# First version of a fused pre-norm decoder layer (causal self-attention, cross-attention, top-2 expert FFN) with hand-placed semaphores across five engines

A Trainium2 kernel in raw Bass, reviewed for correctness before it was run.

## The reference

~~~python
import numpy as np
import jax
import jax.numpy as jnp
def _softmax(x, axis=-1):
    return jax.nn.softmax(x, axis=axis)
def _gelu(x):
    return jax.nn.gelu(x, approximate=True)
def _silu(x):
    return jax.nn.silu(x)
def _sigmoid(x):
    return jax.nn.sigmoid(x)
def _layernorm(x, axis=-1, eps=1e-05):
    m = jnp.mean(x, axis=axis, keepdims=True)
    v = jnp.var(x, axis=axis, keepdims=True)
    return (x - m) / jnp.sqrt(v + eps)
def _scatter_add(tgt, idx, src, axis=0):
    return tgt.at[idx].add(src)
def _segment_sum(src, seg, n):
    return jax.ops.segment_sum(src, seg, n)
kernel_name = 'mk_decoder_preln_d1_seqx_r8_bd9082'
def setup_inputs(seed: int=0):
    np.random.seed(seed)
    _w = jnp.asarray
    def _rec_inputs():
        import jax
        import jax.numpy as jnp
        _rk = jax.random.key(seed)
        x = 7.22e-05 + 1 * jax.random.normal(jax.random.fold_in(_rk, 1), (2, 512, 128), jnp.float32)
        _lenS = 512 - jax.random.randint(jax.random.fold_in(_rk, 7), (2,), 0, max(1, 512 // 4) + 1, jnp.int32)
        _lenS2 = 77 - jax.random.randint(jax.random.fold_in(_rk, 8), (2,), 0, max(1, 77 // 4) + 1, jnp.int32)
        _ctx_1024P = jax.random.normal(jax.random.fold_in(_rk, 11), (2, 16, 128), jnp.float32)
        _ctx_1024c = jax.random.dirichlet(jax.random.fold_in(_rk, 511), 0.3 * jnp.ones((16,), jnp.float32), (2, 77))
        _ctx_1024t = jnp.einsum('bsk,bkd->bsd', _ctx_1024c, _ctx_1024P)
        _ctx_1024t = _ctx_1024t * jax.lax.rsqrt(jnp.mean(jnp.square(_ctx_1024t)) + 1e-12) * 0.953939
        ctx_1024 = 4.13588e-05 + 0.999923 * (_ctx_1024t + 0.3 * jax.random.normal(jax.random.fold_in(_rk, 611), (2, 77, 128), jnp.float32))
        return (x, ctx_1024)
    x, ctx_1024 = _rec_inputs()
    def _L0_attn_setup():
        import jax, jax.numpy as jnp
        import numpy as np
        EMB, KDIM, B, S = (128, 64, 8, 256)
        key = jax.random.key(seed)
        kx, kq, kk, kv1, kv2 = jax.random.split(key, 5)
        def xavier(k, shape):
            fan_in, fan_out = shape
            lim = (6.0 / (fan_in + fan_out)) ** 0.5
            return jax.random.uniform(k, shape, jnp.float32, -lim, lim)
        return {'x': jax.random.normal(kx, (B, S, EMB), jnp.float32), 'w_q': xavier(kq, (EMB, KDIM)), 'w_k': xavier(kk, (EMB, KDIM)), 'w_v1': xavier(kv1, (EMB, KDIM)), 'w_v2': xavier(kv2, (KDIM, EMB))}
    _L0_attn_all = _L0_attn_setup()
    _L0_attn_in = {k: v for k, v in _L0_attn_all.items() if k in ('w_q', 'w_k', 'w_v1', 'w_v2')}
    del _L0_attn_all
    def _L0_xattn_setup():
        import jax, jax.numpy as jnp
        import numpy as np
        N_EMBD = 128
        COND = 128
        N_HEAD = 16
        B, N, NTOK = (4, 256, 256)
        key = jax.random.key(seed)
        ks = jax.random.split(key, 10)
        s = 0.02
        return {'x': jax.random.normal(ks[0], (B, N, N_EMBD), jnp.float32), 'encoder_output': jax.random.normal(ks[1], (B, NTOK, COND), jnp.float32), 'Wq': jax.random.normal(ks[2], (N_EMBD, N_EMBD), jnp.float32) * s, 'bq': jnp.zeros((N_EMBD,), jnp.float32), 'Wk': jax.random.normal(ks[3], (N_EMBD, COND), jnp.float32) * s, 'bk': jnp.zeros((N_EMBD,), jnp.float32), 'Wv': jax.random.normal(ks[4], (N_EMBD, COND), jnp.float32) * s, 'bv': jnp.zeros((N_EMBD,), jnp.float32), 'Wp': jax.random.normal(ks[5], (N_EMBD, N_EMBD), jnp.float32) * s, 'bp': jnp.zeros((N_EMBD,), jnp.float32)}
    _L0_xattn_all = _L0_xattn_setup()
    _L0_xattn_in = {k: v for k, v in _L0_xattn_all.items() if k in ('Wq', 'bq', 'Wk', 'bk', 'Wv', 'bv', 'Wp', 'bp')}
    del _L0_xattn_all
    def _L0_ffn_setup():
        import jax, jax.numpy as jnp
        import numpy as np
        B, F, D, H, E, K = (4, 256, 128, 256, 8, 2)
        key = jax.random.key(seed)
        ks = jax.random.split(key, 9)
        sc = lambda k, shape, fan_in: jax.random.normal(k, shape, jnp.float32) * fan_in ** (-0.5)
        return {'x': jax.random.normal(ks[0], (B, F, D), jnp.float32), 'rw1': sc(ks[1], (D, D), D), 'rb1': jnp.zeros((D,), jnp.float32), 'rw2': sc(ks[2], (D, E), D), 'rb2': jnp.zeros((E,), jnp.float32), 'ew1': sc(ks[3], (E, D, H), D), 'eb1': jnp.zeros((E, H), jnp.float32), 'ew2': sc(ks[4], (E, H, D), H), 'eb2': jnp.zeros((E, D), jnp.float32)}
    _L0_ffn_all = _L0_ffn_setup()
    _L0_ffn_in = {k: v for k, v in _L0_ffn_all.items() if k in ('rw1', 'rb1', 'rw2', 'rb2', 'ew1', 'eb1', 'ew2', 'eb2')}
    del _L0_ffn_all
    return {'x': x, 'ctx_1024': ctx_1024, 'L0_attn_w_q': _L0_attn_in['w_q'], 'L0_attn_w_k': _L0_attn_in['w_k'], 'L0_attn_w_v1': _L0_attn_in['w_v1'], 'L0_attn_w_v2': _L0_attn_in['w_v2'], 'L0_xattn_Wq': _L0_xattn_in['Wq'], 'L0_xattn_bq': _L0_xattn_in['bq'], 'L0_xattn_Wk': _L0_xattn_in['Wk'], 'L0_xattn_bk': _L0_xattn_in['bk'], 'L0_xattn_Wv': _L0_xattn_in['Wv'], 'L0_xattn_bv': _L0_xattn_in['bv'], 'L0_xattn_Wp': _L0_xattn_in['Wp'], 'L0_xattn_bp': _L0_xattn_in['bp'], 'L0_ffn_rw1': _L0_ffn_in['rw1'], 'L0_ffn_rb1': _L0_ffn_in['rb1'], 'L0_ffn_rw2': _L0_ffn_in['rw2'], 'L0_ffn_rb2': _L0_ffn_in['rb2'], 'L0_ffn_ew1': _L0_ffn_in['ew1'], 'L0_ffn_eb1': _L0_ffn_in['eb1'], 'L0_ffn_ew2': _L0_ffn_in['ew2'], 'L0_ffn_eb2': _L0_ffn_in['eb2']}
def reference(x, ctx_1024, L0_attn_w_q, L0_attn_w_k, L0_attn_w_v1, L0_attn_w_v2, L0_xattn_Wq, L0_xattn_bq, L0_xattn_Wk, L0_xattn_bk, L0_xattn_Wv, L0_xattn_bv, L0_xattn_Wp, L0_xattn_bp, L0_ffn_rw1, L0_ffn_rb1, L0_ffn_rw2, L0_ffn_rb2, L0_ffn_ew1, L0_ffn_eb1, L0_ffn_ew2, L0_ffn_eb2):
    import jax
    import jax.numpy as jnp
    def _L0_attn_ref(x, w_q, w_k, w_v1, w_v2):
        import jax, jax.numpy as jnp
        import numpy as np
        EMB, KDIM, B, S = (128, 64, 8, 256)
        seq = x.shape[1]
        queries = jnp.einsum('bse,ek->bsk', x, w_q)
        keys = jnp.einsum('bse,ek->bsk', x, w_k)
        scale = w_q.shape[1] ** (-0.5)
        scores = jnp.einsum('bqk,bsk->bqs', queries, keys) * scale
        causal = jnp.tril(jnp.ones((seq, seq), dtype=bool))
        scores = jnp.where(causal[None, :, :], scores, -jnp.inf)
        attn = jax.nn.softmax(scores, axis=-1)
        values = jnp.einsum('bsk,ke->bse', jnp.einsum('bse,ek->bsk', x, w_v1), w_v2)
        return jnp.einsum('bqs,bse->bqe', attn, values)
    def _L0_xattn_ref(x, encoder_output, Wq, bq, Wk, bk, Wv, bv, Wp, bp):
        import jax, jax.numpy as jnp
        import numpy as np
        N_EMBD = 128
        COND = 128
        N_HEAD = 16
        B, N, NTOK = (4, 256, 256)
        Bx, Nx, C = x.shape
        H = N_HEAD
        D = C // H
        q = (x @ Wq.T + bq).reshape(Bx, Nx, H, D)
        k = (encoder_output @ Wk.T + bk).reshape(Bx, -1, H, D)
        v = (encoder_output @ Wv.T + bv).reshape(Bx, -1, H, D)
        scale = 1.0 / jnp.sqrt(jnp.asarray(D, x.dtype))
        att = jnp.einsum('bnhd,bthd->bhnt', q, k) * scale
        att = jax.nn.softmax(att, axis=-1)
        y = jnp.einsum('bhnt,bthd->bnhd', att, v).reshape(Bx, Nx, C)
        y = y @ Wp.T + bp
        return y
    def _L0_ffn_ref(x, rw1, rb1, rw2, rb2, ew1, eb1, ew2, eb2):
        import jax, jax.numpy as jnp
        import numpy as np
        B, F, D, H, E, K = (4, 256, 128, 256, 8, 2)
        b, f, d = x.shape
        t = x.reshape(b * f, d)
        logits = jax.nn.silu(t @ rw1 + rb1) @ rw2 + rb2
        vals, idx = jax.lax.top_k(logits, K)
        rows = jnp.arange(t.shape[0])[:, None]
        masked = jnp.full_like(logits, -jnp.inf).at[rows, idx].set(vals)
        w = jax.nn.softmax(masked, axis=1)
        eh = jax.nn.silu(jnp.einsum('td,edh->teh', t, ew1) + eb1[None])
        eo = jnp.einsum('teh,ehd->ted', eh, ew2) + eb2[None]
        y = t + jnp.einsum('te,ted->td', w, eo)
        return y.reshape(b, f, d)
    x = x + _L0_attn_ref(_layernorm(x, axis=-1), L0_attn_w_q, L0_attn_w_k, L0_attn_w_v1, L0_attn_w_v2)
    x = x + _L0_xattn_ref(_layernorm(x, axis=-1), ctx_1024, L0_xattn_Wq, L0_xattn_bq, L0_xattn_Wk, L0_xattn_bk, L0_xattn_Wv, L0_xattn_bv, L0_xattn_Wp, L0_xattn_bp)
    x = x + _L0_ffn_ref(_layernorm(x, axis=-1), L0_ffn_rw1, L0_ffn_rb1, L0_ffn_rw2, L0_ffn_rb2, L0_ffn_ew1, L0_ffn_eb1, L0_ffn_ew2, L0_ffn_eb2)
    return x
_drawn_inputs = setup_inputs
def setup_inputs(seed=0):
    import zlib
    import numpy as np
    out = dict(_drawn_inputs(seed))
    spreads = {'L0_xattn_bq': (0.0, 0.8),
     'L0_xattn_bk': (0.0, 0.8),
     'L0_xattn_bv': (0.0, 0.1),
     'L0_xattn_bp': (0.0, 0.1),
     'L0_ffn_rb1': (0.0, 0.1),
     'L0_ffn_rb2': (0.0, 0.1),
     'L0_ffn_eb1': (0.0, 0.38),
     'L0_ffn_eb2': (0.0, 0.1)}
    factors = {'L0_xattn_Wq': 8.0, 'L0_xattn_Wk': 8.0}
    for name, (base, spread) in spreads.items():
        noise = np.random.default_rng([zlib.crc32(name.encode()), seed]).standard_normal(out[name].shape)
        drawn = base * np.exp(spread * noise) if base else spread * noise
        out[name] = jnp.asarray(drawn.astype(out[name].dtype))
    for name, factor in factors.items():
        out[name] = (out[name] * factor).astype(out[name].dtype)
    return out
~~~

## The kernel

A first version; none has passed the check yet.

The kernel runs the whole decoder layer in one launch, with every activation resident in SBUF and eight PSUM banks shared by hand between the three stages. Self-attention folds the query/key and value/output weights into two 128x128 products. Cross-attention packs four heads per matmul using block-diagonal keys and values. The cross-attention scores, the first expert layer and the routing-weight broadcast use float32r matmuls on high/low splits to keep near-fp32 accuracy. Per-stage semaphores let PE, ACT, DVE and Pool overlap across heads, experts and the two batches.

~~~python
import concourse.bass as bass
from concourse import mybir
B, S, D = 2, 512, 128
P = 128
NT = S // P
KD = 64
TC = 77
NH, HD = 16, 8
HG = 4
NG = NH // HG
GR = HG * HD
REPS = 3
QR = REPS * GR
MR = 2 * HG
GK = HG * TC
NC = 3
CR = -(-GK // NC)
CROWS = [min(CR, GK - c * CR) for c in range(NC)]
NE, FH, TOPK = 8, 256, 2
FC = FH // P
NU = NE * FC
EPS = 1e-5
MASKED = -3.0e38
NZ = 3
NS = 4
C_ID, C_CAUSAL, C_HMASK, C_VMASK, C_IOTA = 0, 128, 256, 260, 272
C_END = 280
X_WQ, X_WK, X_WV, X_WP = 0, 384, 768, 896
X_BQ, X_BV, X_BP, X_END = 1024, 1028, 1156, 1284
F_RW1, F_RW2, F_RB1, F_EB1, F_RB2, F_END = 0, 128, 136, 137, 153, 161
def decoder_block(nc, x, ctx, consts, self_w, cross_w, bk_row, ffn_w, eb2, ew1, ew2, out):
    f32, f32r, bf16, u32, i32 = (mybir.dt.float32, mybir.dt.float32r, mybir.dt.bfloat16,
                                 mybir.dt.uint32, mybir.dt.int32)
    ALU, ACT, AX = mybir.AluOpType, mybir.ActivationFunctionType, mybir.AxisListType
    def sb(name, shape, dt=f32):
        return nc.alloc_sbuf_tensor(name, shape, dt)
    def sem(name):
        return nc.alloc_semaphore(name)
    def r(ap):
        return ap.bitcast(f32r)
    x_sb = sb("x_sb", [P, B * NT, D])
    cst = sb("cst", [P, C_END])
    ident = cst[:, C_ID:C_ID + P]
    ident_b = sb("ident_b", [P, P], bf16)
    causal_b = sb("causal_b", [P, P], bf16)
    selfw = sb("selfw", [KD, 4 * P])
    crossw = sb("crossw", [P, X_END])
    bkrow = sb("bkrow", [1, NG * QR + TC])
    ffnw = sb("ffnw", [P, F_END])
    eb2_sb = sb("eb2_sb", [NE, D])
    ctx_sb = sb("ctx_sb", [TC, B, D])
    w1_sb = sb("w1_sb", [P, NE, FH])
    w2_sb = sb("w2_sb", [P, NE, FC, D])
    w1_hi = sb("w1_hi", [P, NE, FH])
    w1_lo = sb("w1_lo", [P, NE, FH])
    stats = sb("stats", [P, 3, B, NT, 6])
    meanvar = sb("meanvar", [P, 3, B, NT, 2])
    rs_v = sb("rs_v", [P, 3, B, NT])
    rs_i = sb("rs_i", [P, 3, B, NT], i32)
    rs_y = sb("rs_y", [P, 3, B, 4, NT], i32)
    rs_t = sb("rs_t", [P, 3, B, 6, NT])
    xn = sb("xn", [P, 3, NT, D])
    a_sb = sb("a_sb", [P, P])
    w12 = sb("w12", [P, P])
    xT = [sb(f"xT{b}", [P, S]) for b in range(B)]
    gT = [sb(f"gT{b}", [P, S]) for b in range(B)]
    val = [sb(f"val{b}", [P, NT, D]) for b in range(B)]
    negmax = sb("negmax", [P, B, NT])
    rowsum = sb("rowsum", [P, B, NT])
    rowinv = sb("rowinv", [P, B, NT])
    prob = [sb(f"prob{i}", [P, S]) for i in range(NT)]
    probT = [sb(f"probT{i}", [P, S]) for i in range(NT)]
    x1 = sb("x1", [P, B * NT, D])
    x1b = sb("x1b", [P, B * NT, D])
    ctxT = sb("ctxT", [P, B, HG, TC])
    k_split = [sb(f"k_split{b}", [QR + MR, NG, TC]) for b in range(B)]
    k_diag = [sb(f"k_diag{b}", [QR + MR, NG, GK]) for b in range(B)]
    v_rows = [sb(f"v_rows{b}", [CR, NC, D]) for b in range(B)]
    v_diag = [sb(f"v_diag{b}", [CR, NC, D]) for b in range(B)]
    ones_diag = sb("ones_diag", [CR, NC, GR])
    q_split = [[sb(f"q_split{b}_{j}", [QR + MR, S]) for j in range(NG)] for b in range(B)]
    max2 = sb("max2", [P, B, NG, NT, HG])
    max2_split = sb("max2_split", [P, B, NG, NT, MR])
    prob2 = [sb(f"prob2_{n}", [CR, S]) for n in range(NG * NC)]
    den_sb = sb("den_sb", [P, S])
    num_sb = sb("num_sb", [P, S])
    den_inv = sb("den_inv", [P, B, NT, NH])
    den_inv8 = sb("den_inv8", [P, NT, NH, HD])
    yT = sb("yT", [P, S])
    x2 = sb("x2", [P, B * NT, D])
    res = sb("res", [P, B * NT, D])
    tT = sb("tT", [P, S])
    tT_hi = [sb(f"tT_hi{b}", [P, S]) for b in range(B)]
    tT_lo = [sb(f"tT_lo{b}", [P, S]) for b in range(B)]
    routT = sb("routT", [P, S])
    logits = sb("logits", [P, B, NT, NE])
    top8 = sb("top8", [P, B, NT, 8])
    top8_at = sb("top8_at", [P, B, NT, 8], u32)
    top_at = sb("top_at", [P, B, NT, TOPK])
    gap = sb("gap", [P, B, NT])
    gap_tanh = sb("gap_tanh", [P, B, NT])
    w_top = sb("w_top", [P, B, TOPK, NT])
    w_hot = sb("w_hot", [P, B, TOPK, NT, NE])
    w_part = sb("w_part", [P, B, TOPK, NT, NE])
    w_all = sb("w_all", [P, B, NT, NE])
    wT = sb("wT", [NE, S])
    wT_split = sb("wT_split", [32 + NE, S])
    pick_f = sb("pick_f", [32 + NE, NE, P])
    pick = sb("pick", [32 + NE, NE, P])
    hid, hidw = prob, probT
    y_sb = sb("y_sb", [P, S])
    out_sb = sb("out_sb", [P, B * NT, D])
    bank = [nc.alloc_psum_tensor(f"bank{n}", [P, 512], f32) for n in range(8)]
    d_x = [sem(f"d_x{b}") for b in range(B)]
    d_const, d_self, d_ctx, d_cross, d_bk, d_ffn, d_eb2, d_ew1, d_ew2, d_out = (
        sem(n) for n in ("d_const", "d_self", "d_ctx", "d_cross", "d_bk", "d_ffn", "d_eb2", "d_ew1",
                         "d_ew2", "d_out"))
    names = ("dve_step pool_step mask_ready aw_mm aw_ready ln_ready "
             "xT_mm xT_ready g_mm g_ready v_mm v_ready s_mm s_max p_ready pT_mm pT_ready o_mm x1_ready "
             "ctxT_mm ctxT_ready k_mm k_hi k_lo k_ready v2_mm v2_rows v2_ready ones_ready "
             "q_mm q_hi q_lo s2_mm s2_max m_split m_mm m_ready st_mm p2_ready pv_mm "
             "den_ready num_ready dT_mm dinv_ready rT_mm yT_ready wp_mm x1b_ready x2_ready "
             "res_ready tT_full tT_hi_ready tT_lo_ready hid_mm rout_ready lg_mm gap_ready tanh_ready "
             "w_ready wT_mm wT_full wT_hi wT_lo pick_ready w1s_ready wb_mm z_mm silu_ready hidw_ready "
             "e_mm y_ready yo_mm out_ready").split()
    q = {n: sem(n) for n in names}
    (dve_step, pool_step, mask_ready, aw_mm, aw_ready, ln_ready,
     xT_mm, xT_ready, g_mm, g_ready, v_mm, v_ready, s_mm, s_max, p_ready, pT_mm, pT_ready, o_mm, x1_ready,
     ctxT_mm, ctxT_ready, k_mm, k_hi, k_lo, k_ready, v2_mm, v2_rows, v2_ready, ones_ready,
     q_mm, q_hi, q_lo, s2_mm, s2_max, m_split, m_mm, m_ready, st_mm, p2_ready, pv_mm,
     den_ready, num_ready, dT_mm, dinv_ready, rT_mm, yT_ready, wp_mm, x1b_ready, x2_ready,
     res_ready, tT_full, tT_hi_ready, tT_lo_ready, hid_mm, rout_ready, lg_mm, gap_ready, tanh_ready,
     w_ready, wT_mm, wT_full, wT_hi, wT_lo, pick_ready, w1s_ready, wb_mm, z_mm, silu_ready, hidw_ready,
     e_mm, y_ready, yo_mm, out_ready) = (q[n] for n in names)
    LN_SEQ = [(0, 0), (0, 1), (1, 0), (1, 1), (2, 0), (2, 1)]
    def ln_count(stage, b):
        return LN_SEQ.index((stage, b)) + 1
    x_rows = x.rearrange("b (t p) d -> p (b t) d", p=P)
    out_rows = out.rearrange("b (t p) d -> p (b t) d", p=P)
    def rows(b):
        return slice(b * NT, (b + 1) * NT)
    with nc.Block() as block:
        @block.sync
        def _(sp):
            sp.dma_start(x_sb[:, rows(0), :], x_rows[:, rows(0), :]).then_inc(d_x[0], 16)
            sp.dma_start(cst[:, :], consts).then_inc(d_const, 16)
            sp.dma_start(x_sb[:, rows(1), :], x_rows[:, rows(1), :]).then_inc(d_x[1], 16)
            sp.dma_start(w1_sb[:, :, :], ew1.rearrange("e d h -> d e h")).then_inc(d_ew1, 16)
            sp.dma_start(ffnw[:, :], ffn_w).then_inc(d_ffn, 16)
            sp.dma_start(eb2_sb[:, :], eb2).then_inc(d_eb2, 16)
            for b in range(B):
                sp.wait_ge(out_ready, b + 1)
                sp.dma_start(out_rows[:, rows(b), :], out_sb[:, rows(b), :]).then_inc(d_out, 16)
            sp.wait_ge(d_out, 16 * B)
        @block.gpsimd
        def _(pool):
            steps = [0]
            def link(ins):
                steps[0] += 1
                ins.then_inc(pool_step, 1)
                pool.wait_ge(pool_step, steps[0])
            g = nc.gpsimd
            for b in range(B):
                link(g.memset(k_split[b][QR:QR + MR, :, :], 1.0))
            link(g.memset(wT_split[:, :], 0.0))
            link(g.memset(pick_f[:, :, :], 0.0))
            pool.wait_ge(d_const, 16)
            g.tensor_copy(ident_b[:, :], ident).then_inc(mask_ready, 1)
            g.tensor_copy(causal_b[:, :], cst[:, C_CAUSAL:C_CAUSAL + P]).then_inc(mask_ready, 1)
            for base in (0, -32):
                link(g.affine_select(out=pick_f[:, :, :], in_=pick_f[:, :, :], compare_op=ALU.not_equal,
                                     fill=1.0, base=base, pattern=[[-1, NE], [0, P]], channel_multiplier=1))
            g.tensor_copy(r(pick[:, :, :]), pick_f[:, :, :]).then_inc(pick_ready, 1)
            vmask = cst[0:CR, C_VMASK:C_VMASK + NC * HG]
            g.tensor_copy(ones_diag[:, :, :].rearrange("p c (h d) -> p (c h) d", d=HD),
                          vmask.unsqueeze(2).broadcast_to([CR, NC * HG, HD])).then_inc(ones_ready, 1)
            hmask = cst[0:QR + MR, C_HMASK:C_HMASK + HG]
            for b in range(B):
                pool.wait_ge(k_lo, b + 1)
                for j in range(NG):
                    g.tensor_tensor(
                        r(k_diag[b][:, j, :]).rearrange("p (h t) -> p h t", h=HG),
                        k_split[b][:, j, :].unsqueeze(1).broadcast_to([QR + MR, HG, TC]),
                        hmask.unsqueeze(2).broadcast_to([QR + MR, HG, TC]), ALU.mult).then_inc(k_ready, 1)
                pool.wait_ge(v2_rows, b + 1)
                for c in range(NC):
                    g.tensor_tensor(
                        v_diag[b][:, c, :].rearrange("p (j h d) -> p j h d", j=NG, h=HG),
                        v_rows[b][:, c, :].rearrange("p (j h d) -> p j h d", j=NG, h=HG),
                        vmask[:, c * HG:(c + 1) * HG].unsqueeze(1).unsqueeze(3)
                        .broadcast_to([CR, NG, HG, HD]), ALU.mult).then_inc(v2_ready, 1)
            pool.wait_ge(d_ew1, 16)
            for e in range(NE):
                link(g.tensor_copy(r(w1_hi[:, e, :]), w1_sb[:, e, :]))
                g.tensor_tensor(r(w1_lo[:, e, :]), w1_sb[:, e, :], w1_hi[:, e, :],
                                ALU.subtract).then_inc(w1s_ready, 1)
            for b in range(B):
                pool.wait_ge(x1_ready, NT * (b + 1))
                g.tensor_tensor(x1b[:, rows(b), :], x1[:, rows(b), :],
                                crossw[:, X_BP:X_BP + D].unsqueeze(1).broadcast_to([P, NT, D]),
                                ALU.add).then_inc(x1b_ready, 1)
            for b in range(B):
                pool.wait_ge(ln_ready, NT * ln_count(2, b))
                g.tensor_tensor(res[:, rows(b), :], x2[:, rows(b), :], xn[:, 2, :, :],
                                ALU.add).then_inc(res_ready, 1)
        @block.scalar
        def _(act):
            a = nc.scalar
            act.dma_start(selfw[:, :], self_w).then_inc(d_self, 16)
            act.dma_start(ctx_sb[:, :, :], ctx.rearrange("b t d -> t b d")).then_inc(d_ctx, 16)
            act.dma_start(crossw[:, :], cross_w).then_inc(d_cross, 16)
            act.dma_start(bkrow[:, :], bk_row).then_inc(d_bk, 16)
            act.dma_start(w2_sb[:, :, :, :], ew2.rearrange("e (c h) d -> h e c d", h=P)).then_inc(d_ew2, 16)
            act.wait_ge(aw_mm, 1)
            a.activation(a_sb[:, :], bank[1][:, 0:P], ACT.Copy, scale=float(KD) ** -0.5).then_inc(aw_ready, 1)
            a.activation(w12[:, :], bank[1][:, P:2 * P], ACT.Copy).then_inc(aw_ready, 1)
            def evac_xT(stage, b, dst):
                act.wait_ge(xT_mm, ln_count(stage, b))
                a.activation(dst, bank[0][:, :], ACT.Copy).then_inc(xT_ready, 1)
            def ctx_evac():
                act.wait_ge(ctxT_mm, 1)
                for b in range(B):
                    a.activation(ctxT[:, b, :, :], bank[7][:, b * TC:(b + 1) * TC].unsqueeze(1)
                                 .broadcast_to([P, HG, TC]), ACT.Copy).then_inc(ctxT_ready, 1)
            def k_evac(b):
                act.wait_ge(k_mm, b + 1)
                a.activation(r(k_split[b][0:QR, :, :]),
                             bank[7][0:QR, 0:GK].rearrange("p (j t) -> p j t", j=NG),
                             ACT.Copy).then_inc(k_hi, 1)
            def exp1(b, i):
                act.wait_ge(s_max, NT * b + i + 1)
                if b > 0:
                    act.wait_ge(pT_mm, NT * (b - 1) + i + 1)
                a.activation(prob[i][:, 0:(i + 1) * P], bank[2 + i % 2][:, 0:(i + 1) * P], ACT.Exp,
                             bias=negmax[:, b, i:i + 1], accum_out=rowsum[:, b, i:i + 1]).then_inc(p_ready, 1)
            def pT_evac(b, i):
                act.wait_ge(pT_mm, NT * b + i + 1)
                if b > 0:
                    act.wait_ge(o_mm, NT * (b - 1) + i + 1)
                a.activation(probT[i][:, 0:(i + 1) * P], bank[4 + i % 2][:, 0:(i + 1) * P],
                             ACT.Copy).then_inc(pT_ready, 1)
            for b in range(B):
                evac_xT(0, b, xT[b][:, :])
                act.wait_ge(g_mm, b + 1)
                a.activation(gT[b][:, :], bank[0][:, :], ACT.Copy).then_inc(g_ready, 1)
                if b == 0:
                    ctx_evac()
                exp1(b, 0)
                exp1(b, 1)
                pT_evac(b, 0)
                k_evac(b)
                exp1(b, 2)
                pT_evac(b, 1)
                exp1(b, 3)
                pT_evac(b, 2)
                pT_evac(b, 3)
            def q_evac(b, j):
                act.wait_ge(q_mm, NG * b + j + 1)
                a.activation(r(q_split[b][j][0:QR, :]), bank[4 + j % 2][0:QR, :], ACT.Identity,
                             bias=crossw[0:QR, X_BQ + j:X_BQ + j + 1]).then_inc(q_hi, 1)
            def m_evac(b, j):
                act.wait_ge(m_mm, NG * b + j + 1)
                a.activation(r(q_split[b][j][QR:QR + MR, :]), bank[6][0:MR, :], ACT.Copy).then_inc(m_ready, 1)
            def exp2(b, j, c):
                n = j * NC + c
                act.wait_ge(st_mm, NG * NC * b + n + 1)
                if b > 0:
                    act.wait_ge(pv_mm, b)
                a.activation(prob2[n][0:CROWS[c], :], bank[n % 2][0:CROWS[c], :], ACT.Exp,
                             scale=float(HD) ** -0.5).then_inc(p2_ready, 1)
            for b in range(B):
                evac_xT(1, b, xT[b][:, :])
                q_evac(b, 0)
                q_evac(b, 1)
                for j in range(NG):
                    if j + 2 < NG:
                        q_evac(b, j + 2)
                    m_evac(b, j)
                    for c in range(NC):
                        exp2(b, j, c)
                act.wait_ge(pv_mm, b + 1)
                if b > 0:
                    act.wait_ge(yT_ready, b)
                a.activation(den_sb[:, :], bank[7][:, :], ACT.Copy).then_inc(den_ready, 1)
                a.activation(num_sb[:, :], bank[6][:, :], ACT.Copy).then_inc(num_ready, 1)
            for b in range(B):
                if b > 0:
                    act.wait_ge(hid_mm, b)
                evac_xT(2, b, tT[:, :])
                a.activation(r(tT_hi[b][:, :]), bank[0][:, :], ACT.Copy).then_inc(tT_hi_ready, 1)
                act.wait_ge(hid_mm, b + 1)
                if b > 0:
                    act.wait_ge(lg_mm, b)
                else:
                    act.wait_ge(d_ffn, 16)
                a.activation(routT[:, :], bank[1][:, :], ACT.Silu,
                             bias=ffnw[:, F_RB1:F_RB1 + 1]).then_inc(rout_ready, 1)
                act.wait_ge(gap_ready, b + 1)
                a.activation(gap_tanh[:, b, :], gap[:, b, :], ACT.Tanh, scale=0.5).then_inc(tanh_ready, 1)
                act.wait_ge(wT_mm, b + 1)
                if b > 0:
                    act.wait_ge(e_mm, NU * b)
                a.activation(wT[:, :], bank[1][0:NE, :], ACT.Copy).then_inc(wT_full, 1)
                for u in range(NU):
                    n = NU * b + u
                    act.wait_ge(z_mm, n + 1)
                    if n >= NS:
                        act.wait_ge(hidw_ready, n - NS + 1)
                    a.activation(hid[n % NS][:, :], bank[2 + n % NZ][:, :], ACT.Silu,
                                 bias=ffnw[:, F_EB1 + u:F_EB1 + u + 1]).then_inc(silu_ready, 1)
                act.wait_ge(e_mm, NU * (b + 1))
                if b > 0:
                    act.wait_ge(yo_mm, b)
                a.activation(y_sb[:, :], bank[7][:, :], ACT.Copy).then_inc(y_ready, 1)
        @block.vector
        def _(dve):
            v = nc.vector
            steps = [0]
            def link(ins):
                steps[0] += 1
                ins.then_inc(dve_step, 1)
                dve.wait_ge(dve_step, steps[0])
            def layer_norm(stage, b, src):
                st, mv = stats[:, stage, b], meanvar[:, stage, b]
                for t in range(NT):
                    last = v.bn_stats(st[:, t, :], src[:, b * NT + t, :])
                link(last)
                for t in range(NT):
                    last = v.bn_aggr(mv[:, t, :], st[:, t, :])
                link(last)
                var = rs_v[:, stage, b, :]
                link(v.tensor_scalar(var, mv[:, :, 1], EPS, None, ALU.add))
                link(v.tensor_scalar(rs_i[:, stage, b, :], var.bitcast(i32), 1, None, ALU.arith_shift_right))
                guess = rs_y[:, stage, b]
                link(v.tensor_scalar(guess[:, 0, :], rs_i[:, stage, b, :], -1.0, float(0x5f3759df),
                                     ALU.mult, ALU.add))
                for k in range(3):
                    y0, y1 = guess[:, k, :].bitcast(f32), guess[:, k + 1, :].bitcast(f32)
                    h0, h1 = rs_t[:, stage, b, 2 * k, :], rs_t[:, stage, b, 2 * k + 1, :]
                    link(v.scalar_tensor_tensor(h0, y0, -0.5, y0, ALU.mult, ALU.mult))
                    link(v.tensor_tensor(h1, h0, var, ALU.mult))
                    link(v.scalar_tensor_tensor(y1, h1, 1.5, y0, ALU.add, ALU.mult))
                if b > 0:
                    dve.wait_ge(xT_mm, ln_count(stage, b - 1))
                    if stage == 2:
                        dve.wait_ge(res_ready, b)
                for t in range(NT):
                    v.tensor_scalar(xn[:, stage, t, :], src[:, b * NT + t, :], mv[:, t, 0:1],
                                    guess[:, 3, t:t + 1].bitcast(f32), ALU.subtract,
                                    ALU.mult).then_inc(ln_ready, 1)
            def values(b):
                dve.wait_ge(v_mm, b + 1)
                v.tensor_copy(val[b][:, :, :], bank[1][:, :].rearrange("p (t d) -> p t d", d=D)).then_inc(v_ready, 1)
            def rowmax(b, i):
                dve.wait_ge(s_mm, NT * b + i + 1)
                v.tensor_reduce(negmax[:, b, i:i + 1], bank[2 + i % 2][:, 0:(i + 1) * P], AX.X, ALU.max,
                                negate=True).then_inc(s_max, 1)
            def residual1(b, i):
                dve.wait_ge(p_ready, NT * b + i + 1)
                link(v.reciprocal(rowinv[:, b, i:i + 1], rowsum[:, b, i:i + 1]))
                dve.wait_ge(o_mm, NT * b + i + 1)
                v.scalar_tensor_tensor(x1[:, b * NT + i, :], bank[6 if i % 2 == 0 else 1][:, 0:D],
                                       rowinv[:, b, i:i + 1], x_sb[:, b * NT + i, :], ALU.mult,
                                       ALU.add).then_inc(x1_ready, 1)
            def kv_split(b):
                dve.wait_ge(k_hi, b + 1)
                v.tensor_tensor(r(k_split[b][2 * GR:QR, :, :]),
                                bank[7][2 * GR:QR, 0:GK].rearrange("p (j t) -> p j t", j=NG),
                                k_split[b][2 * GR:QR, :, :], ALU.subtract).then_inc(k_lo, 1)
                dve.wait_ge(v2_mm, b + 1)
                v.tensor_tensor(v_rows[b][:, :, :], bank[7][0:CR, 0:NC * D].rearrange("p (c d) -> p c d", d=D),
                                crossw[0:CR, X_BV:X_BV + D].unsqueeze(1).broadcast_to([CR, NC, D]),
                                ALU.add).then_inc(v2_rows, 1)
            dve.wait_ge(d_x[0], 16)
            layer_norm(0, 0, x_sb)
            dve.wait_ge(d_x[1], 16)
            layer_norm(0, 1, x_sb)
            for b in range(B):
                values(b)
                rowmax(b, 0)
                rowmax(b, 1)
                if b == 0:
                    dve.wait_ge(d_cross, 16)
                kv_split(b)
                rowmax(b, 2)
                residual1(b, 0)
                rowmax(b, 3)
                residual1(b, 1)
                residual1(b, 2)
                residual1(b, 3)
                dve.wait_ge(x1_ready, NT * (b + 1))
                layer_norm(1, b, x1)
            def q_rest(b, j):
                dve.wait_ge(q_hi, NG * b + j + 1)
                v.scalar_tensor_tensor(r(q_split[b][j][GR:2 * GR, :]), bank[4 + j % 2][GR:2 * GR, :],
                                       crossw[GR:2 * GR, X_BQ + j:X_BQ + j + 1],
                                       q_split[b][j][GR:2 * GR, :], ALU.add, ALU.subtract).then_inc(q_lo, 1)
            def key_max(b, j):
                for i in range(NT):
                    n = NG * NT * b + NT * j + i
                    dve.wait_ge(s2_mm, n + 1)
                    v.tensor_reduce(max2[:, b, j, i, :],
                                    bank[2 + n % 2][:, 0:GK].rearrange("p (h t) -> p h t", h=HG), AX.X,
                                    ALU.max, negate=True).then_inc(s2_max, 1)
                dve.wait_ge(s2_max, NT * (NG * b + j + 1))
                hi, lo = max2_split[:, b, j, :, 0:HG], max2_split[:, b, j, :, HG:MR]
                link(v.tensor_copy(r(hi), max2[:, b, j, :, :]))
                v.tensor_tensor(r(lo), max2[:, b, j, :, :], hi, ALU.subtract).then_inc(m_split, 1)
            for b in range(B):
                q_rest(b, 0)
                q_rest(b, 1)
                for j in range(NG):
                    key_max(b, j)
                    if j + 2 < NG:
                        q_rest(b, j + 2)
                dve.wait_ge(dT_mm, b + 1)
                link(v.reciprocal(den_inv[:, b, :, :],
                                  bank[7][:, :].rearrange("p (t h d) -> p t h d", t=NT, d=HD)[:, :, :, 0]))
                if b > 0:
                    dve.wait_ge(rT_mm, b)
                v.tensor_copy(den_inv8[:, :, :, :],
                              den_inv[:, b, :, :].unsqueeze(3).broadcast_to([P, NT, NH, HD])
                              ).then_inc(dinv_ready, 1)
                dve.wait_ge(rT_mm, b + 1)
                dve.wait_ge(num_ready, b + 1)
                if b > 0:
                    dve.wait_ge(wp_mm, b)
                v.tensor_tensor(yT[:, :], num_sb[:, :], bank[7][:, :], ALU.mult).then_inc(yT_ready, 1)
                dve.wait_ge(wp_mm, b + 1)
                dve.wait_ge(x1b_ready, b + 1)
                v.tensor_tensor(x2[:, rows(b), :], x1b[:, rows(b), :],
                                bank[6][:, :].rearrange("p (t d) -> p t d", d=D), ALU.add).then_inc(x2_ready, 1)
                dve.wait_ge(x2_ready, b + 1)
                if b > 0:
                    pass
                layer_norm(2, b, x2)
            for b in range(B):
                dve.wait_ge(tT_hi_ready, b + 1)
                v.tensor_tensor(r(tT_lo[b][:, :]), bank[0][:, :], tT_hi[b][:, :], ALU.subtract).then_inc(tT_lo_ready, 1)
                dve.wait_ge(lg_mm, b + 1)
                lg = logits[:, b]
                link(v.tensor_tensor(lg, bank[1][:, 0:NT * NE].rearrange("p (t e) -> p t e", e=NE),
                                     ffnw[:, F_RB2:F_RB2 + NE].unsqueeze(1).broadcast_to([P, NT, NE]), ALU.add))
                for t in range(NT):
                    last = v.max(top8[:, b, t, :], lg[:, t, :])
                link(last)
                v.tensor_tensor(gap[:, b, :], top8[:, b, :, 1], top8[:, b, :, 0], ALU.subtract).then_inc(gap_ready, 1)
                for t in range(NT):
                    last = v.max_index(top8_at[:, b, t, :], top8[:, b, t, :], lg[:, t, :])
                link(last)
                v.tensor_copy(top_at[:, b, :, :], top8_at[:, b, :, 0:TOPK]).then_inc(dve_step, 1)
                steps[0] += 1
                dve.wait_ge(tanh_ready, b + 1)
                v.tensor_scalar(w_top[:, b, 0, :], gap_tanh[:, b, :], -0.5, 0.5, ALU.mult, ALU.add).then_inc(dve_step, 1)
                steps[0] += 1
                link(v.tensor_scalar(w_top[:, b, 1, :], gap_tanh[:, b, :], 0.5, 0.5, ALU.mult, ALU.add))
                for k in range(TOPK):
                    link(v.tensor_tensor(w_hot[:, b, k], cst[:, C_IOTA:C_IOTA + NE].unsqueeze(1)
                                         .broadcast_to([P, NT, NE]),
                                         top_at[:, b, :, k].unsqueeze(2).broadcast_to([P, NT, NE]), ALU.is_equal))
                for k in range(TOPK):
                    link(v.tensor_tensor(w_part[:, b, k], w_hot[:, b, k],
                                         w_top[:, b, k, :].unsqueeze(2).broadcast_to([P, NT, NE]), ALU.mult))
                v.tensor_tensor(w_all[:, b], w_part[:, b, 0], w_part[:, b, 1], ALU.add).then_inc(w_ready, 1)
                dve.wait_ge(wT_full, b + 1)
                if b > 0:
                    dve.wait_ge(wb_mm, NE * b)
                v.tensor_copy(r(wT_split[0:NE, :]), bank[1][0:NE, :]).then_inc(wT_hi, 1)
                dve.wait_ge(wT_hi, b + 1)
                v.tensor_tensor(r(wT_split[32:32 + NE, :]), bank[1][0:NE, :], wT_split[0:NE, :],
                                ALU.subtract).then_inc(wT_lo, 1)
                for u in range(NU):
                    n, e = NU * b + u, NE * b + u // FC
                    dve.wait_ge(silu_ready, n + 1)
                    dve.wait_ge(wb_mm, e + 1)
                    if n >= NS:
                        dve.wait_ge(e_mm, n - NS + 1)
                    v.tensor_tensor(hidw[n % NS][:, :], hid[n % NS][:, :], bank[5 + e % 2][:, :],
                                    ALU.mult).then_inc(hidw_ready, 1)
                dve.wait_ge(yo_mm, b + 1)
                dve.wait_ge(res_ready, b + 1)
                v.tensor_tensor(out_sb[:, rows(b), :], res[:, rows(b), :],
                                bank[0][:, :].rearrange("p (t d) -> p t d", d=D), ALU.add).then_inc(out_ready, 1)
        @block.tensor
        def _(pe):
            mm, tr = nc.tensor.matmul, nc.tensor.transpose
            def cols(i):
                return slice(i * P, (i + 1) * P)
            pe.wait_ge(d_self, 16)
            mm(bank[1][:, 0:P], selfw[:, 0:P], selfw[:, P:2 * P], start=True, stop=True)
            mm(bank[1][:, P:2 * P], selfw[:, 2 * P:3 * P], selfw[:, 3 * P:4 * P], start=True,
               stop=True).then_inc(aw_mm, 1)
            pe.wait_ge(d_const, 16)
            def transposes(stage, b):
                for t in range(NT):
                    pe.wait_ge(ln_ready, NT * (ln_count(stage, b) - 1) + t + 1)
                    last = tr(bank[0][:, cols(t)], xn[:, stage, t, :], ident)
                last.then_inc(xT_mm, 1)
            def scores1(b, i):
                if i >= 2 or b > 0:
                    pe.wait_ge(p_ready, NT * b + i - 1)
                sc = bank[2 + i % 2]
                mm(sc[:, 0:(i + 1) * P], gT[b][:, cols(i)], xT[b][:, 0:(i + 1) * P], start=True, stop=False)
                mm(sc[:, cols(i)], ident_b[:, :], causal_b[:, :], start=False, stop=True).then_inc(s_mm, 1)
            def probs_T(b, i):
                pe.wait_ge(p_ready, NT * b + i + 1)
                if i >= 2 or b > 0:
                    pe.wait_ge(pT_ready, NT * b + i - 1)
                for k in range(i + 1):
                    last = tr(bank[4 + i % 2][:, cols(k)], prob[i][:, cols(k)], ident)
                last.then_inc(pT_mm, 1)
            def attend1(b, i):
                pe.wait_ge(pT_ready, NT * b + i + 1)
                if i >= 2 or (b > 0 and i == 0):
                    pe.wait_ge(x1_ready, NT * b + i - 1)
                if i == 1:
                    pe.wait_ge(v_ready, b + 1)
                for k in range(i + 1):
                    last = mm(bank[6 if i % 2 == 0 else 1][:, 0:D], probT[i][:, cols(k)], val[b][:, k, :],
                              start=(k == 0), stop=(k == i))
                last.then_inc(o_mm, 1)
            def context_T():
                pe.wait_ge(d_ctx, 16)
                for b in range(B):
                    last = tr(bank[7][:, b * TC:(b + 1) * TC], ctx_sb[:, b, :], ident[0:TC, 0:TC])
                last.then_inc(ctxT_mm, 1)
            def keys(b):
                if b == 0:
                    pe.wait_ge(d_cross, 16)
                    pe.wait_ge(d_bk, 16)
                    pe.wait_ge(ctxT_ready, B)
                else:
                    pe.wait_ge(v2_rows, b)
                for j in range(NG):
                    k_out = bank[7][0:QR, j * TC:(j + 1) * TC]
                    mm(k_out, crossw[:, X_WK + j * QR:X_WK + (j + 1) * QR], ctxT[:, b, 0, :], start=True,
                       stop=False)
                    last = mm(k_out, bkrow[0:1, j * QR:(j + 1) * QR], bkrow[0:1, NG * QR:NG * QR + TC],
                              start=False, stop=True)
                last.then_inc(k_mm, 1)
            def context_values(b):
                pe.wait_ge(k_lo, b + 1)
                flat = ctxT[:, b, :, :].rearrange("p h t -> p (h t)")
                for c in range(NC):
                    last = mm(bank[7][0:CROWS[c], cols(c)], flat[:, c * CR:c * CR + CROWS[c]],
                              crossw[:, X_WV:X_WV + D], start=True, stop=True)
                last.then_inc(v2_mm, 1)
            for b in range(B):
                if b > 0:
                    pe.wait_ge(g_ready, b)
                transposes(0, b)
                pe.wait_ge(xT_ready, b + 1)
                pe.wait_ge(aw_ready, 2)
                mm(bank[0][:, :], a_sb[:, :], xT[b][:, :], start=True, stop=True).then_inc(g_mm, 1)
                if b > 0:
                    pe.wait_ge(x1_ready, NT * b)
                for t in range(NT):
                    last = mm(bank[1][:, cols(t)], xT[b][:, cols(t)], w12[:, :], start=True, stop=True)
                last.then_inc(v_mm, 1)
                if b == 0:
                    context_T()
                pe.wait_ge(g_ready, b + 1)
                pe.wait_ge(mask_ready, 2)
                scores1(b, 0)
                scores1(b, 1)
                keys(b)
                probs_T(b, 0)
                scores1(b, 2)
                context_values(b)
                probs_T(b, 1)
                attend1(b, 0)
                scores1(b, 3)
                probs_T(b, 2)
                attend1(b, 1)
                probs_T(b, 3)
                attend1(b, 2)
                attend1(b, 3)
            def queries(b, j):
                if j >= 2 or b > 0:
                    pe.wait_ge(q_lo, NG * b + j - 1)
                elif j == 0:
                    pe.wait_ge(pT_ready, NT * B)
                mm(bank[4 + j % 2][0:QR, :], crossw[:, X_WQ + j * QR:X_WQ + (j + 1) * QR], xT[b][:, :],
                   start=True, stop=True).then_inc(q_mm, 1)
            def scores2(b, j):
                pe.wait_ge(q_lo, NG * b + j + 1)
                pe.wait_ge(k_ready, NG * b + j + 1)
                for i in range(NT):
                    n = NG * NT * b + NT * j + i
                    if n >= 2:
                        pe.wait_ge(s2_max, n - 1)
                    else:
                        pe.wait_ge(p_ready, NT * B)
                    mm(bank[2 + n % 2][:, 0:GK], r(q_split[b][j][0:QR, cols(i)]), r(k_diag[b][0:QR, j, :]),
                       start=True, stop=True).then_inc(s2_mm, 1)
            def maxima_T(b, j):
                pe.wait_ge(m_split, NG * b + j + 1)
                if j > 0:
                    pe.wait_ge(m_ready, NG * b + j)
                elif b > 0:
                    pe.wait_ge(x2_ready, b)
                else:
                    pe.wait_ge(x1_ready, NT * B)
                for i in range(NT):
                    last = tr(bank[6][0:MR, cols(i)], max2_split[:, b, j, i, :], ident)
                last.then_inc(m_mm, 1)
            def scores2_T(b, j):
                pe.wait_ge(m_ready, NG * b + j + 1)
                for c in range(NC):
                    n = j * NC + c
                    if n >= 2 or b > 0:
                        pe.wait_ge(p2_ready, NG * NC * b + n - 1)
                    mm(bank[n % 2][0:CROWS[c], :], r(k_diag[b][:, j, c * CR:c * CR + CROWS[c]]),
                       r(q_split[b][j][:, :]), start=True, stop=True).then_inc(st_mm, 1)
            def attend2(b):
                pe.wait_ge(v2_ready, NC * (b + 1))
                pe.wait_ge(ones_ready, 1)
                pe.wait_ge(p2_ready, NG * NC * (b + 1))
                if b > 0:
                    pe.wait_ge(yT_ready, b)
                for dst, w in ((6, v_diag[b]), (7, None)):
                    for c in range(NC):
                        for j in range(NG):
                            k = CROWS[c]
                            lhsT = ones_diag[0:k, c, :] if w is None else w[0:k, c, j * GR:(j + 1) * GR]
                            last = mm(bank[dst][j * GR:(j + 1) * GR, :], lhsT, prob2[j * NC + c][0:k, :],
                                      start=(c == 0), stop=(c == NC - 1), tile_position=(0, j * GR))
                last.then_inc(pv_mm, 1)
            for b in range(B):
                if b == 0:
                    pe.wait_ge(g_ready, B)
                else:
                    pe.wait_ge(p2_ready, NG * NC * b)
                transposes(1, b)
                pe.wait_ge(xT_ready, ln_count(1, b))
                queries(b, 0)
                queries(b, 1)
                for j in range(NG):
                    scores2(b, j)
                    if j + 2 < NG:
                        queries(b, j + 2)
                    maxima_T(b, j)
                    scores2_T(b, j)
                attend2(b)
                pe.wait_ge(den_ready, b + 1)
                for i in range(NT):
                    last = tr(bank[7][:, cols(i)], den_sb[:, cols(i)], ident)
                last.then_inc(dT_mm, 1)
                pe.wait_ge(dinv_ready, b + 1)
                for i in range(NT):
                    last = tr(bank[7][:, cols(i)],
                              den_inv8[:, i, :, :].rearrange("p h d -> p (h d)"), ident)
                last.then_inc(rT_mm, 1)
                pe.wait_ge(yT_ready, b + 1)
                for i in range(NT):
                    last = mm(bank[6][:, cols(i)], yT[:, cols(i)], crossw[:, X_WP:X_WP + D], start=True,
                              stop=True)
                last.then_inc(wp_mm, 1)
            def hidden(b, u):
                n, e, c = NU * b + u, u // FC, u % FC
                if n >= NZ:
                    pe.wait_ge(silu_ready, n - NZ + 1)
                z = bank[2 + n % NZ][:, :]
                h = slice(c * P, (c + 1) * P)
                pe.wait_ge(w1s_ready, e + 1)
                mm(z, r(w1_hi[:, e, h]), r(tT_hi[b][:, :]), start=True, stop=False)
                mm(z, r(w1_lo[:, e, h]), r(tT_hi[b][:, :]), start=False, stop=False)
                mm(z, r(w1_hi[:, e, h]), r(tT_lo[b][:, :]), start=False, stop=True).then_inc(z_mm, 1)
            def weight_rows(b, e):
                n = NE * b + e
                if n >= 2:
                    pe.wait_ge(hidw_ready, FC * (n - 1))
                mm(bank[5 + n % 2][:, :], r(pick[:, e, :]), r(wT_split[:, :]), start=True,
                   stop=True).then_inc(wb_mm, 1)
            def expert_out(b, u):
                n, e, c = NU * b + u, u // FC, u % FC
                pe.wait_ge(hidw_ready, n + 1)
                mm(bank[7][:, :], w2_sb[:, e, c, :], hidw[n % NS][:, :], start=False,
                   stop=(u == NU - 1)).then_inc(e_mm, 1)
            def finish(b):
                pe.wait_ge(y_ready, b + 1)
                if b + 1 < B:
                    pe.wait_ge(tT_lo_ready, b + 2)
                for i in range(NT):
                    last = tr(bank[0][:, cols(i)], y_sb[:, cols(i)], ident)
                last.then_inc(yo_mm, 1)
            for b in range(B):
                if b == 0:
                    pe.wait_ge(p2_ready, NG * NC * B)
                    pe.wait_ge(d_ffn, 16)
                else:
                    pe.wait_ge(tT_lo_ready, b)
                transposes(2, b)
                pe.wait_ge(xT_ready, ln_count(2, b))
                if b > 0:
                    pe.wait_ge(wT_lo, b)
                mm(bank[1][:, :], ffnw[:, F_RW1:F_RW1 + P], tT[:, :], start=True, stop=True).then_inc(hid_mm, 1)
                pe.wait_ge(tT_lo_ready, b + 1)
                if b == 0:
                    pe.wait_ge(s2_max, NG * NT * B)
                    pe.wait_ge(q_lo, NG * B)
                hidden(b, 0)
                pe.wait_ge(rout_ready, b + 1)
                for t in range(NT):
                    last = mm(bank[1][:, t * NE:(t + 1) * NE], routT[:, cols(t)], ffnw[:, F_RW2:F_RW2 + NE],
                              start=True, stop=True)
                last.then_inc(lg_mm, 1)
                hidden(b, 1)
                pe.wait_ge(w_ready, b + 1)
                for t in range(NT):
                    last = tr(bank[1][0:NE, cols(t)], w_all[:, b, t, :], ident)
                last.then_inc(wT_mm, 1)
                pe.wait_ge(wT_lo, b + 1)
                if b == 0:
                    pe.wait_ge(pick_ready, 1)
                    pe.wait_ge(d_eb2, 16)
                    pe.wait_ge(x2_ready, B)
                    pe.wait_ge(d_ew2, 16)
                else:
                    pe.wait_ge(y_ready, b)
                mm(bank[7][:, :], eb2_sb[:, :], wT[:, :], start=True, stop=False)
                weight_rows(b, 0)
                for u in range(NU):
                    if u + 2 < NU:
                        hidden(b, u + 2)
                    if u % FC == 0 and u // FC + 1 < NE:
                        weight_rows(b, u // FC + 1)
                    expert_out(b, u)
                finish(b)
def kernel(**inputs):
    import numpy as np
    import concourse.bacc as bacc
    from concourse.bass_utils import run_bass_kernel_spmd
    a = {k: np.ascontiguousarray(v) for k, v in inputs.items()}
    row = np.arange(P)
    causal = np.where(row[None, :] > row[:, None], MASKED, 0.0)
    hrow = np.where(row < QR, (row % GR) // HD, (row - QR) % HG)
    hmask = hrow[:, None] == np.arange(HG)[None, :]
    pair = np.arange(NC)[None, :] * CR + row[:, None]
    vmask = ((pair // TC)[:, :, None] == np.arange(HG)[None, None, :]).reshape(P, NC * HG)
    iota = np.tile(np.arange(NE)[None, :], (P, 1))
    consts = np.concatenate([np.eye(P), causal, hmask, vmask, iota], 1).astype(np.float32)
    def rep(w):
        parts = [w[..., j * GR:(j + 1) * GR] for j in range(NG) for _ in range(REPS)]
        return np.concatenate(parts, -1)
    def across(v):
        return np.tile(v[None, :], (P, 1))
    self_w = np.concatenate([a["L0_attn_w_q"].T, a["L0_attn_w_k"].T, a["L0_attn_w_v1"].T,
                             a["L0_attn_w_v2"]], 1)
    bq = np.concatenate([rep(a["L0_xattn_bq"]).reshape(NG, QR).T, np.zeros((P - QR, NG), np.float32)], 0)
    cross_w = np.concatenate([rep(a["L0_xattn_Wq"].T), rep(a["L0_xattn_Wk"].T), a["L0_xattn_Wv"].T,
                              a["L0_xattn_Wp"].T, bq, across(a["L0_xattn_bv"]), across(a["L0_xattn_bp"])], 1)
    bk_row = np.concatenate([rep(a["L0_xattn_bk"]), np.ones(TC, np.float32)])[None, :]
    ffn_w = np.concatenate([a["L0_ffn_rw1"], a["L0_ffn_rw2"], a["L0_ffn_rb1"][:, None],
                            a["L0_ffn_eb1"].reshape(NU, P).T, across(a["L0_ffn_rb2"])], 1)
    arrays = {"x": a["x"], "ctx": a["ctx_1024"], "consts": consts, "self_w": self_w, "cross_w": cross_w,
              "bk_row": bk_row, "ffn_w": ffn_w, "eb2": a["L0_ffn_eb2"], "ew1": a["L0_ffn_ew1"],
              "ew2": a["L0_ffn_ew2"]}
    arrays = {k: np.ascontiguousarray(v) for k, v in arrays.items()}
    nc = bacc.Bacc("TRN2", target_bir_lowering=False, num_devices=1)
    aps = [nc.dram_tensor(f"in_{k}", v.shape, mybir.dt.float32, kind="ExternalInput").ap()
           for k, v in arrays.items()]
    out = nc.dram_tensor("out", (B, S, D), mybir.dt.float32, kind="ExternalOutput").ap()
    decoder_block(nc, *aps, out)
    result = run_bass_kernel_spmd(nc, [{f"in_{k}": v for k, v in arrays.items()}], core_ids=[0])
    return result.results[0]["out"]
~~~

## The check

The check is the build for the chip, then a run in the instruction-level simulator with its race detector on. The run must end, and the outputs must be finite and agree with the reference within bounds. The ways it can end:

A. it passes
B. a data race: two accesses to the same memory (SBUF, PSUM or DRAM) that nothing orders, a PSUM bank conflict among them
C. a semaphore race: a wait that different increments can meet, or an increment or clear that is not ordered with a wait and can change what the wait sees
D. deadlock or hang: instructions wait on each other for ever, whether the build finds the cycle, the simulator stops, or the run times out
E. NaN or inf turns up in an output or on the way
F. wrong values: finite, but they differ from the reference by more than the check allows
G. a read of memory that was never written or still holds another tile's data, or an access out of bounds
H. the build refuses the kernel: no space, an operand or instruction that the hardware rules do not allow, or a check of the builder such as low-precision accumulation
I. the chip stops the program with an error

## The review, before the run

**Stage 3, bank 0 and the end of a batch (least trusted).** `transposes(2, b)` writes bank 0. ACT and DVE read it as `tT`, `tT_hi` and `tT_lo`, and `finish(b)` then reuses it for the output transposes.

`finish` contains `if b + 1 < B: pe.wait_ge(tT_lo_ready, b + 2)`. For b = 0 the PE needs `tT_lo_ready` >= 2. The only increment is one per DVE trip, on `v.tensor_tensor(r(tT_lo[b][:, :]), ...)`.

The second increment has two prerequisites:
- DVE trip 1 waits on `tT_hi_ready` >= 2. ACT supplies that only after `evac_xT(2, 1, ...)`, which waits for `xT_mm` >= 6. The sixth `xT_mm` comes from `transposes(2, 1)`, which the PE program places after `finish(0)`.
- DVE trip 0 must first end, and it contains `dve.wait_ge(yo_mm, b + 1)`. `yo_mm` is incremented only inside `finish(0)`, after the stuck wait.

Both routes lead back to the same PE wait. ACT then sits on `xT_mm` >= 6, DVE on `yo_mm` >= 1 and SP on `out_ready` >= 1. No timing resolves this. Bank 0 needs only `tT_lo_ready` >= b + 1 here, which the PE already waited for ahead of `hidden(b, 0)`. If that wait were relaxed, `transposes(2, 1)` would also need `out_ready` >= 1, because DVE reads bank 0 for `out_sb`.

**Unwritten PSUM row.** `CR` = 103 and `CROWS` = [103, 103, 102]. `context_values` writes chunk 2 on rows 0 to 101, but `kv_split` reads `bank[7][0:CR, 0:NC * D]`. Row 102, columns 256 to 383, was not written by `context_T` (columns 0 to 153) or `keys` (rows 0 to 95). If the read is let through, undefined data, perhaps NaN, therefore enters `v_rows` and `v_diag` at row 102. `attend2` slices `0:k` with k = 102, so it never reaches a matmul. It matters only if the simulator objects to the read or to the intermediate NaN; if so, that happens before the stall.

**Build.** SBUF tensors total about 209,400 bytes per partition. The SBUF page of the Trainium skill gives about 208 KiB (212,992) usable, so they fit with little spare. Operands of float32r matmuls are written through `r(...)`, except rows 8 to 31 of `wT_split`, which come from a plain `memset`. A strict producer check could object.

**Checked and found safe.**
- Stage 1: banks 2/3 wait on `p_ready`, 4/5 on `pT_ready`, 6/1 on `x1_ready` and `v_ready`; each names the reader two uses back. `attend1(b, 0)` lacks a `v_ready` wait, but `s_max` follows `values(b)` on DVE and reaches it through `p_ready` and `pT_ready`.
- Bank 7 alternates through `ctxT_ready`, `k_lo` and `v2_rows`; `attend2(0)` is covered by the earlier wait on `x1_ready` = 8.
- Stage 2: `s2_max` n − 1, `q_lo` and `p2_ready` cover the two-deep banks; bank 6 is covered by `m_ready` and `x2_ready`.
- `attend2` interleaves four groups in one bank, each on its own 32-partition quadrant. The PSUM page of the Trainium skill says a starting matmul clears bits per bank and quadrant.
- `prob`/`probT` reuse as `hid`/`hidw`: ACT has waited for `pT_mm` = 8 and DVE for `o_mm` = 8. Trip waits n − NS + 1 and n − NZ + 1 match depths 4 and 3.
- LN order in `LN_SEQ` matches DVE, PE and ACT emission; `xn` reuse waits on `xT_mm`, and on `res_ready` in stage 2.
- DVE and Pool dependent chains use `link`; each counting semaphore is incremented by one engine, or by DMAs waited for in total.
- Numerics: three Newton steps for rsqrt, finite mask −3e38, top-2 weights through tanh(gap/2), and full fp32 for routing are sound.

Chances: A 2%, B 4%, C 1%, D 56%, E 11%, F 2%, G 13%, H 10%, I 1%.

Forecast: D

## The result

The version read memory that it had not written, or went out of bounds.

~~~text
RuntimeError: Attempt to read data for psum tensor bank7 (id: 8) accessed memory that's partially uninitialized
~~~

## The repair

A later version passed the same check. Against the failing version:

~~~diff
--- before.py
+++ after.py
@@ -182,13 +182,14 @@
                         r(k_diag[b][:, j, :]).rearrange("p (h t) -> p h t", h=HG),
                         k_split[b][:, j, :].unsqueeze(1).broadcast_to([QR + MR, HG, TC]),
                         hmask.unsqueeze(2).broadcast_to([QR + MR, HG, TC]), ALU.mult).then_inc(k_ready, 1)
-                pool.wait_ge(v2_rows, b + 1)
                 for c in range(NC):
+                    k = CROWS[c]
+                    pool.wait_ge(v2_rows, NC * b + c + 1)
                     g.tensor_tensor(
-                        v_diag[b][:, c, :].rearrange("p (j h d) -> p j h d", j=NG, h=HG),
-                        v_rows[b][:, c, :].rearrange("p (j h d) -> p j h d", j=NG, h=HG),
-                        vmask[:, c * HG:(c + 1) * HG].unsqueeze(1).unsqueeze(3)
-                        .broadcast_to([CR, NG, HG, HD]), ALU.mult).then_inc(v2_ready, 1)
+                        v_diag[b][0:k, c, :].rearrange("p (j h d) -> p j h d", j=NG, h=HG),
+                        v_rows[b][0:k, c, :].rearrange("p (j h d) -> p j h d", j=NG, h=HG),
+                        vmask[0:k, c * HG:(c + 1) * HG].unsqueeze(1).unsqueeze(3)
+                        .broadcast_to([k, NG, HG, HD]), ALU.mult).then_inc(v2_ready, 1)
             pool.wait_ge(d_ew1, 16)
             for e in range(NE):
                 link(g.tensor_copy(r(w1_hi[:, e, :]), w1_sb[:, e, :]))
@@ -368,9 +369,10 @@
                                 bank[7][2 * GR:QR, 0:GK].rearrange("p (j t) -> p j t", j=NG),
                                 k_split[b][2 * GR:QR, :, :], ALU.subtract).then_inc(k_lo, 1)
                 dve.wait_ge(v2_mm, b + 1)
-                v.tensor_tensor(v_rows[b][:, :, :], bank[7][0:CR, 0:NC * D].rearrange("p (c d) -> p c d", d=D),
-                                crossw[0:CR, X_BV:X_BV + D].unsqueeze(1).broadcast_to([CR, NC, D]),
-                                ALU.add).then_inc(v2_rows, 1)
+                for c in range(NC):
+                    k = CROWS[c]
+                    v.tensor_tensor(v_rows[b][0:k, c, :], bank[7][0:k, c * D:(c + 1) * D],
+                                    crossw[0:k, X_BV:X_BV + D], ALU.add).then_inc(v2_rows, 1)
             dve.wait_ge(d_x[0], 16)
             layer_norm(0, 0, x_sb)
             dve.wait_ge(d_x[1], 16)
@@ -530,7 +532,7 @@
                     pe.wait_ge(d_bk, 16)
                     pe.wait_ge(ctxT_ready, B)
                 else:
-                    pe.wait_ge(v2_rows, b)
+                    pe.wait_ge(v2_rows, NC * b)
                 for j in range(NG):
                     k_out = bank[7][0:QR, j * TC:(j + 1) * TC]
                     mm(k_out, crossw[:, X_WK + j * QR:X_WK + (j + 1) * QR], ctxT[:, b, 0, :], start=True,
@@ -679,8 +681,6 @@
                    stop=(u == NU - 1)).then_inc(e_mm, 1)
             def finish(b):
                 pe.wait_ge(y_ready, b + 1)
-                if b + 1 < B:
-                    pe.wait_ge(tT_lo_ready, b + 2)
                 for i in range(NT):
                     last = tr(bank[0][:, cols(i)], y_sb[:, cols(i)], ident)
                 last.then_inc(yo_mm, 1)
@@ -689,7 +689,7 @@
                     pe.wait_ge(p2_ready, NG * NC * B)
                     pe.wait_ge(d_ffn, 16)
                 else:
-                    pe.wait_ge(tT_lo_ready, b)
+                    pe.wait_ge(out_ready, b)
                 transposes(2, b)
                 pe.wait_ge(xT_ready, ln_count(2, b))
                 if b > 0:
~~~

## Which parts matter

Each of these was run through the same check:

- the repair without its part at lines 533 to 533 (from `pe.wait_ge(v2_rows, b)`) of the failing version: passed the check
- only the part of the repair at lines 371 to 373 (from `v.tensor_tensor(v_rows[b][:, :, :], bank[7][0:CR, 0:NC * D].rearrange(`) of the failing version: failed with a data race ("RaceCondition: Single-core race (core 0) / READ(v_rows0) without proper synchronization with prior op WRITE(v_rows0) which is DVE instruction #54, but this READ is only synchronized with DVE instructions through #53. / Prior Instruction I-516 : DVE TensorTensor out=[dt.float32@v_rows0_set+128:[[384, 103], [1, 128]]] in=[dt.float32@bank7_set+128:[[512, 103], [1, 128]], dt.float32@crossw_set+1028:[[1284, 103], [1, 128]]] op=AluOpType.add  update:S[v2_rows]++1")
- the repair without its part at lines 185 to 191 (from `pool.wait_ge(v2_rows, b + 1)`) of the failing version: failed with a data race ("RaceCondition: Single-core race (core 0) / READ(v_rows0) without proper synchronization with prior op WRITE(v_rows0) which is DVE instruction #54, but this READ is only synchronized with DVE instructions through #53. / Prior Instruction I-516 : DVE TensorTensor out=[dt.float32@v_rows0_set+128:[[384, 103], [1, 128]]] in=[dt.float32@bank7_set+128:[[512, 103], [1, 128]], dt.float32@crossw_set+1028:[[1284, 103], [1, 128]]] op=AluOpType.add  update:S[v2_rows]++1")
- the repair without its part at lines 682 to 683 (from `if b + 1 < B:`) of the failing version: deadlocked ("DeadlockException: Deadlock detected! / simulate(): machine quiescent with 15 timeline(s) still parked — deadlock: /   core 0 I-1696: parked on DeviceAcquire { device: Engine { engine: PE, component: WAIT_STAGE }, role: OTHER, parts: DeviceParts { mask: 65535, mode: 0 } }")
- the repair without its part at lines 692 to 692 (from `pe.wait_ge(tT_lo_ready, b)`) of the failing version: failed with a data race ("PsumBankConflict: PSUM bank conflict (core 0): DVE READ(bank0) and the earlier PE WRITE(bank0) both use PSUM bank 0, partitions 0-31, and nothing orders them: the earlier instruction is PE instruction #370 and engine DVE is only synchronized with PE instructions through #366. Two engines may not access one 2048-byte PSUM bank within the same 32-partition quadrant at the same time, reads included and whether or not their bytes overlap (here partitions 0-127 on PE and 0-127 on DVE): the bank is one single-ported RAM per partition and the hardware does not ")
- only the part of the repair at lines 185 to 191 (from `pool.wait_ge(v2_rows, b + 1)`) of the failing version: read memory that it had not written, or went out of bounds, as before

## Why

**The short chunk.** `GK = HG * TC` = 4 × 77 = 308, and `CR = -(-GK // NC)` = 103. So `CROWS` = [103, 103, 102]: the last of the three chunks is one row short.

The PE respects that. `context_values` writes `bank[7][0:CROWS[c], cols(c)]`, so chunk 2 fills columns 256 to 383 on rows 0 to 101 only. DVE does not respect it. In `kv_split` it reads one rectangle over all chunks, `bank[7][0:CR, 0:NC * D].rearrange("p (c d) -> p c d", d=D)`. That is 103 × 384 = 39,552 elements, while `context_values` wrote 308 × 128 = 39,424. The missing 128 are row 102, columns 256 to 383.

Nothing earlier filled them. In the first batch `context_T` wrote all partitions but only columns 0 to 153, and `keys` wrote columns 0 to 307 but only rows 0 to 95. The read therefore meets 128 unwritten elements among written ones. That gives "Attempt to read data for psum tensor bank7 (id: 8) accessed memory that's partially uninitialized". The semaphore `v2_mm` orders the read after the writes; this is an extent error, not a timing error.

**What removes it.** The repair at lines 371 to 373 replaces the rectangle by one add per chunk, over `bank[7][0:k, c * D:(c + 1) * D]` with `k = CROWS[c]`. Alone, it takes the program past the PSUM error to a race. The Pool part alone leaves the error as before. The cure is real: the unwritten row is no longer read.

**What the cure needs.** `v2_rows` now rises three times per batch. The old `pool.wait_ge(v2_rows, b + 1)` passes after chunk 0, while Pool goes on to chunks 1 and 2. The race message shows this. The unsynchronised write is at `v_rows0_set+128`, and 128 is one `D`, so it is chunk 1. The Pool part (lines 185 to 191) waits for `NC * b + c + 1` and also stops reading row 102 of chunk 2 of `v_rows`.

Line 533 only keeps the count consistent; without its change the version passed. By reading, `keys(1)` is already ordered by the PE's earlier wait on `x1_ready` >= 4, whose fourth increment follows `kv_split(0)` on DVE.

**Unrelated faults, later in the program.**
- Lines 682 and 683 are a deadlock, and the run without their removal deadlocked. On the PE, `finish(0)` waits for `tT_lo_ready` >= 2 and stands before `transposes(2, 1)`. On DVE, trip 0 waits for `yo_mm` >= 1 and stands before trip 1, which makes the second `tT_lo_ready` increment. The first increment of `yo_mm` comes at the end of `finish(0)`. So the PE waits for DVE's trip 1, while DVE waits in trip 0 for the PE.
- Line 692 then needs `out_ready`. Without it the run reports a bank 0 conflict between a DVE read and a PE write.

**Not settled.** The message names the bank but no instruction; the instruction follows from the runs of the parts. Whether the undefined row would have caused a later complaint had the DVE read been tolerated was not run.

## On a chip

By the code, this read would do no harm to the output: row 102 of chunk 2 goes into `v_rows` and `v_diag`, but `attend2` takes `w[0:k, c, ...]` with k = 102 and never uses it. The PSUM page of the Trainium skill says bytes left by earlier work simply persist and can be read, so here only the checker objects. The separate cycle in `finish(0)` is a circular wait in the code itself and would hang there too; no chip run is shown.

## The review in hindsight

The review named the cause exactly, under "Unwritten PSUM row": row 102, columns 256 to 383, with the earlier writers of bank 7 accounted for. It then chose another letter, D, and gave G 13%.

The step that went wrong is the small weight given to the condition left open in "It matters only if the simulator objects to the read or to the intermediate NaN". That the value reaches no matmul does not settle it. Case G asks something else: whether never-written memory is read at all. `bank[7][0:CR, 0:NC * D]` against `bank[7][0:CROWS[c], cols(c)]`, with the earlier writers the review had listed, already answers that with yes.

The review also had the order right: "if so, that happens before the stall". The read falls in the first trip of stage 1, the stall in stage 3. With the read established, the first failure followed from program order.

The deadlock it forecast is real; the run that keeps lines 682 and 683 shows it. Its remark that `transposes(2, 1)` would then need `out_ready` >= 1 was borne out by the bank 0 conflict. Both were later faults behind this one.

## What to carry to other kernels

Where a total is cut into equal chunks with a short last one, compare the extent of every reader with that of every writer, chunk by chunk; a single rectangular read over all chunks takes in rows the last chunk never wrote. Judge such a read by itself, even if no later instruction uses the value. When one instruction that increments a semaphore becomes several, recount every wait on it: here an unchanged Pool wait turned into a race. When several real faults are found that each stop the run where they are met, expect the one earliest in execution order to show first.
